# A change to a kernel

A Trainium2 kernel in raw Bass. Each change is traced through the code before it is run; then its result is given, and at the end why.

## The inputs

The reference program's inputs, by name, type and shape:

~~~text
x: float32 [3125, 256]
src: int32 [53125]
dst: int32 [53125]
edge_weight: float32 [53125]
L0_gnn_weight_l: float32 [256, 256]
L0_gnn_bias_l: float32 [256]
L0_gnn_weight_r: float32 [256, 256]
L0_gnn_bias_r: float32 [256]
L0_ffn_gate_w: float32 [256, 8]
L0_ffn_gate_b: float32 [8]
L0_ffn_w1: float32 [8, 256, 1024]
L0_ffn_b1: float32 [8, 1024]
L0_ffn_w2: float32 [8, 1024, 256]
L0_ffn_b2: float32 [8, 256]
~~~

## The kernel

This version passes the check below. Parts that the changes do not touch are left out, as marked.

~~~python
import concourse.bass as bass
from concourse import mybir
from contextlib import ExitStack
P = 128
N_NODES, D, F_HID, N_EXP = 3125, 256, 1024, 8
N_EDGES = 53125
KD = D // P
KF = F_HID // P
NB = -(-N_NODES // P)
LAST = N_NODES - (NB - 1) * P
EP = 125
EC = N_EDGES // EP
SC = 5
CC = EC // SC
UN = 5
NG = NB // UN
PIECE = CC // NG
HALVES = ((0, (PIECE + 1) // 2), ((PIECE + 1) // 2, PIECE))
CAP = 512
NJ = CAP // P
SHORT = -(-NJ * LAST // P)
SHIFT = (NJ - SHORT) * P
REC = 6
ROUNDS = -(-(EP * CC + SHIFT) // CAP)
LW = NB * REC
SLOTS = 489
# ... lines 27 to 39 stand in the diff
    ACT = mybir.ActivationFunctionType
    AX = mybir.AxisListType
    ctx = ExitStack()
    def sb(name, shape, dt):
        return ctx.enter_context(nc.sbuf_tensor(name, shape, dt))
# ... lines 45 to 52 left out
    def sem(name):
        return ctx.enter_context(nc.semaphore(name))
    with ctx:
        ident = sb("ident", [P, P], f32)
        before = sb("before", [EP, EP], bf16)
        upto = sb("upto", [P, P], bf16)
        ones = sb("ones", [P, P], bf16)
# ... lines 60 to 63 left out
        iota_i = sb("iota_i", [P, CAP], i32)
        iota_rank = sb("iota_rank", [P, CAP], f16)
        rev = sb("rev", [P, N_EXP], f32)
# ... lines 67 to 74 stand in the diff
        gb = sb("gb", [1, N_EXP], f32)
        b1_rows = sb("b1_rows", [N_EXP * KF, P], f32)
        b1_cols = sb("b1_cols", [P, N_EXP * KF], f32)
        b2_all = sb("b2_all", [P, N_EXP, D], f32)
# ... lines 79 to 86 left out
        acc = nodes[:, :].rearrange("p (n d) -> p n d", d=D)
        z_sb = nodes[:, 2 * KF * D:2 * KF * D + NT * D].rearrange("p (t d) -> p t d", d=D)
        early = region("early", 2 * NB * D)
        parts = {}
        def place(name, at, words, dt=f32):
            parts[name] = (at, at + words)
            assert at + words <= 2 * NB * D
            return early[:, at:at + words] if dt == f32 else placed(name, "early", at, words, dt)
# ... lines 95 to 101 stand in the diff
        odd = place("odd", parts["xnT"][1], 6 * D).bitcast(i32).rearrange("p (i t d) -> p i t d", i=3, t=2)
        stats = sb("stats", [P, UN, 6], f32)
        moments = sb("moments", [P, NB, 2], f32)
        rstd = sb("rstd", [P, NB, 1], f32)
        moments2 = sb("moments2", [P, UN, 2], f32)
        rstd2 = sb("rstd2", [P, UN, 1], f32)
        xn = sb("xn", [P, UN, D], f32)
        xt = sb("xt", [P, UN, D], f32)
        xr = xn
# ... lines 111 to 117 stand in the diff
        rank_top = sb("rank_top", [EP, 1], f32)
        rank_new = sb("rank_new", [1, 1], f32)
        rank_run = sb("rank_run", [1, 1], f32)
        rank_max = sb("rank_max", [1, 1], i32)
# ... lines 122 to 132 left out
        t_dst = sb("t_dst", [P, (SC + 1) * NB * NJ], u32)
        tmp_dst = sb("tmp_dst", [P, NJ, NB], f32)
        t_src = sb("t_src", [P, (SC + 1) * NB * NJ], f32)
# ... lines 136 to 150 stand in the diff
            return ps_sort[:, i, :] if i < 4 else bank[i - 4][:, :]
        HL = (4, 5, 6, 4, 5)
        AG = (4, 5, 6, 4, 5)
        TP = (0, 1, 2, 3, 0)
# ... lines 155 to 170 stand in the diff
        R = {n: sem("more_" + n) for n in ("rank_ready row_ready sort_used sort_done table_ready idx_ready hot_ready "
# ... lines 172 to 179 stand in the diff
            eng.wait_ge(semaphore, value)
            eng.sem_inc(S["passed"], 1)
        def record_rows(eng, s, g, c0, c1):
# ... lines 183 to 188 left out
        def more_rounds(eng, free, body):
            eng.wait_ge(S["max_ready"], SC)
            largest = eng.value_load(rank_max[0:1, 0:1], min_val=0, max_val=EP * CC + SHIFT)
            with eng.If(largest > CAP):
                eng.wait_ge(S["calm"], 1)
                for name, n in free:
                    eng.sem_inc(R[name], n)
# ... lines 196 to 204 left out
        def _(sp):
# ... lines 206 to 210 left out
            for rows, edge in ((e_src, src), (e_dst, dst), (e_w, edge_weight)):
                sp.dma_start(rows[:, :], edge.rearrange("(p c) -> p c", c=EC)).then_inc(S["edges_in"], 16)
            for g in range(1, NG):
                load_x(g)
            sp.wait_ge(S["consts2"], 1)
            sp.dma_start(acc[0:LAST, NB - 1, :], x[(NB - 1) * P:N_NODES, :]).then_inc(s_x[NG - 1], 16)
            for k in range(KD):
                sp.dma_start(wlr[:, k, D:2 * D], weight_r[k * P:(k + 1) * P, :]).then_inc(S["more_in"], 16)
            sp.dma_start(bias[:, 0, :], bias_l[None, :]).then_inc(S["more_in"], 16)
            sp.dma_start(bias[:, 1, :], bias_r[None, :]).then_inc(S["more_in"], 16)
            sp.dma_start(gw[:, :, :], gate_w.rearrange("(k p) e -> p k e", p=P)).then_inc(S["more_in"], 16)
            sp.dma_start(gb[:, :], gate_b[None, :]).then_inc(S["more_in"], 16)
            sp.dma_start(b1_rows[:, :], b1.rearrange("e (f p) -> (e f) p", p=P)).then_inc(S["more_in"], 16)
            with sp.Fori(0, NG) as g:
                sp.wait_ge(S["h_evac"], g * UN + 2 * UN)
                sp.dma_start(h_rows[bass.ds(g * (UN * P), UN * P), :].rearrange("(n p) d -> p n d", p=P),
                             h_sb[:, bass.ds(g * UN, UN), :]).then_inc(S["h_stored"], 16)
# ... lines 228 to 236 stand in the diff
            def load_w1(e):
                sp.dma_start(w1_raw.rearrange("p (k f) -> p k f", k=KD),
                             w1[bass.ds(e, 1)].rearrange("a (k p) f -> p (a k) f", p=P)).then_inc(S["w1_in"], 16)
            def load_w2(e):
                sp.dma_start(w2_raw.rearrange("p (f d) -> p f d", f=KF),
# ... lines 242 to 273 stand in the diff
            pool.memset(ident[:, :], 0.0)
            pool.memset(before[:, :], 1.0)
            pool.memset(upto[:, :], 1.0)
            pool.iota(iota_block[:, :], pattern=[[1, NB]], base=0, channel_multiplier=0,
                      allow_small_or_imprecise_dtypes=True)
            pool.iota(iota_node[:, :], pattern=[[1, P]], base=0, channel_multiplier=0,
                      allow_small_or_imprecise_dtypes=True)
# ... lines 281 to 286 stand in the diff
            pool.memset(ones_row[:, :], 1.0)
            pool.memset(run[:, :], 1.0)
            pool.memset(fills[:, 0, :], 0.0)
# ... lines 290 to 294 left out
            pool.affine_select(out=ident[:, :], in_=ident[:, :], compare_op=ALU.not_equal, fill=1.0,
                               base=0, pattern=[[-1, P]], channel_multiplier=1)
            pool.affine_select(out=before[:, :], in_=before[:, :], compare_op=ALU.is_gt, fill=0.0,
# ... lines 298 to 305 stand in the diff
            pool.tensor_copy(rec[:, :, 3], e_w[:, :])
            pool.drain()
            pool.tensor_tensor(w_rest, e_w[:, :], rec[:, :, 3], ALU.subtract)
# ... lines 309 to 313 left out
            def rows(g):
# ... lines 315 to 322 left out
            def gathers(Q, n, us=range(UN), short=False):
                for u in us:
                    after(pool, Q["idx_ready"], n * UN + (u + 1))
                    for j in range(SHORT if short and u == UN - 1 else NJ):
# ... lines 327 to 342 stand in the diff
                    gathers(S, g + s * NG)
                gathers(S, s * NG + (NG - 1), short=True)
            def more(s, k):
# ... lines 346 to 365 stand in the diff
                                   w1_parts[:, 0, :, :].rearrange("p k f -> p (k f)").bitcast(f32), ALU.subtract
                                   ).then_inc(S["w1_split"], 1)
            def split_w2(e, s):
                after(pool, S["w2_hi"], e + 1)
# ... lines 370 to 396 stand in the diff
                for s in range(2):
                    expert(2 * q + (1 + s), 1 - s)
# ... lines 399 to 404 stand in the diff
                act.dma_start(wlr[:, k, 0:D], weight_l[k * P:(k + 1) * P, :]).then_inc(S["w_in"], 16)
            act.sem_inc(S["xt_ready"], UN)
            act.sem_inc(S["h_evac"], UN)
# ... lines 408 to 411 left out
            for g in range(NG):
                for t in range(g * UN, (g + 1) * UN):
                    act.wait_ge(S["tp_ready"], UN + t + 1)
                    act.activation(xT[:, t, :], b(TP[t % UN])[:, 0:D], ACT.Copy).then_inc(S["xt_ready"], 1)
# ... lines 416 to 449 left out
            act.wait_ge(S["table_ready"], SC)
            for u in range(UN):
                copy_idx(S, (SC - 1) * NG, (SC - 1) * NG, u)
            def exponent(g):
                act.wait_ge(S["lmax_ready"], g + 1)
                act.activation(sm[:, 1, :, :], sm[:, 0, :, :], ACT.Exp).then_inc(S["exp_ready"], 1)
            def turned(g, u):
                act.wait_ge(S["tp2_ready"], g * UN + (u + 1))
# ... lines 458 to 478 stand in the diff
                act.wait_ge(S["hl_ready"], 8 * e + KF)
                act.activation(w1_parts[:, 0, :, :].rearrange("p k f -> p (k f)"), w1_raw, ACT.Copy
                               ).then_inc(S["w1_hi"], 1)
            def round_w2(e, s, again=True):
                act.wait_ge(S["w2_in"], 16 * e + 16)
                if again:
                    act.wait_ge(S["y_ready"], 2 * e - 2)
                act.activation(w2_parts[s][:, 0, :, :].rearrange("p f d -> p (f d)"), w2_raw, ACT.Copy
                               ).then_inc(S["w2_hi"], 1)
# ... lines 488 to 493 stand in the diff
                    act.wait_ge(S["tpe_ready"], 2 * e + (2 * KD + k + 1))
                    act.activation(xnT[:, 0, k, :], b(k), ACT.Copy).then_inc(S["xn_hi"], 1)
            def hidden(e):
                for f in range(KF):
                    act.wait_ge(S["hl_ready"], 8 * e + (KF + f + 1))
                    act.wait_ge(S["hid_split"], 8 * e + (f + 1))
                    bias_f = b1_cols[:, bass.ds(8 * e + f, 1)]
                    act.activation(hid[:, 0, f, 0:EVEN], b(UP[f])[:, 0:EVEN], ACT.Relu, bias=bias_f)
# ... lines 502 to 507 stand in the diff
                round_w2(e + 1, 1 - s, again)
            rows_hi(0)
            expert(0, 0, again=False)
# ... lines 511 to 515 left out
        def _(pe):
            pe.sem_inc(S["agg_done"], UN)
            pe.sem_inc(S["tp_ready"], UN)
            pe.sem_inc(S["hp_ready"], UN)
            pe.sem_inc(S["hl_ready"], KF)
            pe.sem_inc(S["tpe_ready"], 2 * KD)
            pe.sem_inc(S["sort_used"], 2)
            pe.sem_inc(S["lg_ready"], UN)
            pe.wait_ge(S["const"], 1)
            pe.wait_ge(S["w_in"], 16 * KD)
            def project(g):
                for u in range(UN):
# ... lines 528 to 530 left out
                    for k in range(KD):
                        last = pe.transpose(b(TP[u])[:, k * P:(k + 1) * P], xn[:, u, k * P:(k + 1) * P], ident[:, :])
                    last.then_inc(S["tp_ready"], 1)
                for u in range(UN):
# ... lines 535 to 537 left out
                    for k in range(KD):
                        last = pe.matmul(b(HL[u])[:, 0:D], lhsT=xT[:, t, k * P:(k + 1) * P],
                                         rhs=wlr[:, k, 0:D], start=(k == 0), stop=(k == KD - 1))
                    last.then_inc(S["hp_ready"], 1)
            def base(s):
# ... lines 543 to 549 left out
            def close_sort(Q):
                for j in range(NJ):
                    last = pe.matmul(ps_sort[:, j, 0:LW], lhsT=zero_bf[0:EP, 0:P], rhs=zero_bf[0:EP, 0:LW],
                                     start=False, stop=True)
                last.then_inc(Q["sort_done"], 1)
            def sort_piece(Q, m):
                for i, (c0, c1) in enumerate(HALVES):
                    pe.wait_ge(Q["row_ready"], 2 * m + (i + 1))
                    for c in range(c0, c1):
                        pe.wait_ge(Q["rank_ready"], m * PIECE + (c + 1))
                        for j in range(NJ):
                            last = pe.matmul(ps_sort[:, j, 0:LW], lhsT=at_rank[:, c, j * P:(j + 1) * P],
                                             rhs=at_blk[:, c, :], start=False, stop=False)
                    last.then_inc(Q["sort_used"], 1)
            def aggregate(Q, n, us=range(UN), own=False, at=None, short=False):
                for u in us:
# ... lines 566 to 581 left out
                    for j in range(tiles):
                        last = pe.matmul(b(AG[u])[:, 0:D], lhsT=hot[:, u * NJ + j, :],
# ... lines 584 to 629 left out
            def turn(g, d, u):
                pe.wait_ge(S["x2_ready"], g * UN + (u + 1))
# ... lines 632 to 638 stand in the diff
                for k in range(KD):
                    pe.matmul(LG[d][:, u, :], lhsT=xt[:, u, k * P:(k + 1) * P], rhs=gw[:, k, :],
# ... lines 641 to 660 stand in the diff
                        logits(g, d, u - 2)
# ... lines 662 to 684 stand in the diff
                pe.wait_ge(S["w1_split"], e + 1)
                pe.wait_ge(S["xn_split"], 2 * e + 4)
                for f in range(KF):
                    pe.wait_ge(S["relu_done"], 8 * e + used(UP, f))
                    for k in range(KD):
                        last = split_product(b(UP[f])[:, 0:EVEN], lambda i: w1_parts[:, i, k, f * P:(f + 1) * P],
                                             lambda i: xnT[:, i, k, 0:EVEN], k == 0, k == KD - 1)
                    last.then_inc(S["hl_ready"], 1)
            def down(e, s, h):
                pe.wait_ge(S["w2_split"], e + 1)
                pe.wait_ge(S["y_read"], 2 * e + (h + 1))
                for i in range(2):
                    t = 2 * h + i
                    for f in range(KF):
                        if t == 0:
                            pe.wait_ge(S["hid_split"], 8 * e + (f + 3))
                        last = split_product(b(DOWN[h])[:, i * D:(i + 1) * D],
# ... lines 702 to 704 left out
            def expert(e, s):
                up(e)
                turn_rows(e + 1, 1 - s)
                for h in range(2):
                    down(e, s, h)
# ... lines 710 to 718 left out
        def _(dve):
            dve.sem_inc(S["acc_added"], UN)
            dve.sem_inc(S["xt2_ready"], UN)
            dve.sem_inc(S["xn_split"], 2)
# ... lines 723 to 731 stand in the diff
            countT = count[:, :].rearrange("p (b c) -> p b c", c=CC)
            def block_hot(s):
                dve.tensor_tensor(blkT, blk[:, None, bass.ds(s * CC, CC)].broadcast_to([EP, NB, CC]),
# ... lines 735 to 836 left out
            for i, (data, op, by) in enumerate(((e_src, ALU.logical_shift_right, 7), (e_src, ALU.bitwise_and, 127),
                                                (e_dst, ALU.logical_shift_right, 4), (e_dst, ALU.bitwise_and, 15))):
                last = dve.tensor_scalar(e_bits[:, i, :], data[:, :], by, None, op)
            last.then_inc(S["bits_ready"], 1)
            normalize(0)
            spread(1)
# ... lines 843 to 848 stand in the diff
            block_hot(0)
            dve.sem_inc(S["block_ready"], 1)
# ... lines 851 to 882 left out
            def more(s, k):
# ... lines 884 to 899 left out
                dve.sem_inc(R["swept"], 1)
            more_rounds(dve, (("acc_added", UN),), more)
            dve.sem_inc(S["tail_ready"], 1)
            def smv(i):
                return sm[:, i, :, :]
# ... lines 905 to 918 stand in the diff
                dve.tensor_reduce(MAXL, LG[d], AX.X, ALU.max)
                dve.drain()
                dve.tensor_tensor(smv(0), LG[d], wide(MAXL), ALU.subtract).then_inc(S["lmax_ready"], 1)
# ... lines 922 to 932 stand in the diff
                dve.tensor_tensor(smv(3), smv(3), rev5, ALU.mult)
                dve.drain()
                dve.tensor_reduce(TOP, smv(3), AX.X, ALU.max)
# ... lines 936 to 1051 stand in the diff
_INS = ['x', 'src', 'dst', 'edge_weight', 'L0_gnn_weight_l', 'L0_gnn_bias_l', 'L0_gnn_weight_r', 'L0_gnn_bias_r',
        'L0_ffn_gate_w', 'L0_ffn_gate_b', 'L0_ffn_w1', 'L0_ffn_b1', 'L0_ffn_w2', 'L0_ffn_b2']
def kernel(**inputs):
# ... lines 1055 to 1059 left out
    arrays, args = {}, []
    for name in _INS:
        a = _np.ascontiguousarray(inputs[name])
# ... lines 1063 to 1070 stand in the diff
~~~

## The check

Each version is built for the chip and then run in the instruction-level simulator with its race detector on. The run must end, and the outputs must be finite and agree with the reference within bounds. A version can fail by a data race, a semaphore race, a deadlock, NaN or inf, wrong values, a read of memory that it has not written, or a refusal by the build. The simulator fills memory that was never written with NaN and refuses most reads of bytes that still belong to an earlier tile. The race detector takes semaphore waits and drains, with what follows from them, as order. Queue order serves between TensorE's matmuls and transposes, except in the row-tile case below; on another engine it does not order a compute instruction's write after an earlier compute instruction's read, whatever the distance. It also counts as data races, when nothing orders them, two engines on one PSUM bank and 32-partition quadrant, reads included; two matmuls from different row tiles of one tiling mode into one bank and quadrant; and two Pool instructions in which different Q7 cores both read or both write the same 16 partitions, the cores being counted from each operand's start partition. A wait on an engine's compute instruction covers its earlier compute instructions. Most reads of SBUF or PSUM bytes last written under another tensor's name are refused, padding included.

## Change 1, to the kernel above

~~~diff
--- before.py
+++ after.py
@@ -27,13 +27,14 @@
 EVEN = SLOTS + SLOTS % 2
 ROWS_E = 512
 NT = ROWS_E // P
-ROW = 2 * D + 2
+SEAT = 5
+SW = N_EXP * SEAT
 EPS = 1e-5
 FLT_MAX = 3.4028234663852886e38
 FAR = 65536.0
 assert EP * EC == N_EDGES and SC * CC == EC and NG * PIECE == CC and NG * UN == NB
 def graph_moe(nc, x, src, dst, edge_weight, weight_l, bias_l, weight_r, bias_r,
-              gate_w, gate_b, w1, b1, w2, b2, h_rows, dispatch, out):
+              gate_w, gate_b, w1, b1, w2, b2, h_rows, norm_rows, out):
     f32, f32r, bf16, f16 = mybir.dt.float32, mybir.dt.float32r, mybir.dt.bfloat16, mybir.dt.float16
     i32, u32 = mybir.dt.int32, mybir.dt.uint32
     ALU = mybir.AluOpType
@@ -67,8 +68,9 @@
         token1 = sb("token1", [P, NB], f32)
         valid = sb("valid", [P, NB], f32)
         fills = sb("fills", [P, 3, D], f32)
-        zero_row = sb("zero_row", [P, ROW], f32)
-        zero_bf = sb("zero_bf", [P, LW], bf16)
+        token_i = sb("token_i", [P, 3, NB], i32)
+        token_parts = sb("token_parts", [P, NB, 2], bf16)
+        zero_bf = sb("zero_bf", [P, max(LW, NT * SW)], bf16)
         wlr = sb("wlr", [P, KD, 2 * D], f32)
         bias = sb("bias", [1, 2, D], f32)
         gw = sb("gw", [P, KD, N_EXP], f32)
@@ -95,7 +97,9 @@
         xT = place("xT", 0, NB * D).rearrange("p (n d) -> p n d", d=D)
         h_sb = place("h", NB * D, NB * D).rearrange("p (n d) -> p n d", d=D)
         hot = place("hot", NB * D, UN * NJ * P).rearrange("p (n m) -> p n m", m=P)
-        drow = place("drow", 0, 2 * UN * ROW).rearrange("p (s u w) -> p s u w", s=2, w=ROW)
+        norm = place("norm", 0, 2 * UN * D).rearrange("p (s u d) -> p s u d", s=2, d=D)
+        at_place = place("at_place", parts["hot"][1], UN * ROWS_E // 2).bitcast(bf16).rearrange(
+            "p (u r) -> p u r", u=UN)
         full = place("full", 0, 2 * ROWS_E).rearrange("p (i t) -> p i t", i=2)
         hid = place("hid", parts["full"][1], 2 * KF * ROWS_E, f32r).rearrange("p (i f t) -> p i f t", i=2, f=KF)
         xnT = place("xnT", parts["hid"][1], 2 * KD * ROWS_E, f32r).rearrange("p (i k t) -> p i k t", i=2, k=KD)
@@ -111,7 +115,7 @@
         e_src = sb("e_src", [EP, EC], i32)
         e_dst = sb("e_dst", [EP, EC], i32)
         e_w = sb("e_w", [EP, EC], f32)
-        landed = sb("landed", [P, max(UN * NJ * D, 2 * NT * ROW)], f32)
+        landed = sb("landed", [P, UN * NJ * D], f32)
         fetched = landed[:, 0:UN * NJ * D].rearrange("p (n d) -> p n d", d=D)
         e_bits = landed[0:EP, 0:4 * EC].bitcast(i32).rearrange("p (i c) -> p i c", i=4)
         w_rest = landed[0:EP, 4 * EC:5 * EC]
@@ -136,15 +140,22 @@
         t_w = sb("t_w", [P, (SC + 1) * NB * NJ], f32)
         idx = sb("idx", [P, UN, NJ], u32)
         sm = sb("sm", [P, 8, UN, N_EXP], f32)
-        sc1 = sb("sc1", [P, 8, UN], f32)
+        sc1 = sb("sc1", [P, 5, UN], f32)
         hot_e = sb("hot_e", [P, UN, N_EXP], bf16)
         hot_sum = sb("hot_sum", [P, N_EXP], bf16)
         hot_new = sb("hot_new", [P, N_EXP], f32)
-        slot = sb("slot", [P, UN], u32)
-        xs_norm = landed[:, 0:2 * NT * D].rearrange("p (s t w) -> p s t w", s=2, t=NT)
-        xs = landed[:, 2 * NT * D:2 * NT * ROW].rearrange("p (s t w) -> p s t w", s=2, t=NT)
-        tok = sb("tok", [P, 2, NT], u32)
-        tok_f = sb("tok_f", [P, 2, NT], f32)
+        entry = sb("entry", [P, UN, SEAT], bf16)
+        entry_rest = sb("entry_rest", [P, UN], f32)
+        entries = sb("entries", [P, UN, SW], bf16)
+        seat_token = sb("seat_token", [P, N_EXP, NT], f32)
+        seat_tmp = sb("seat_tmp", [P, N_EXP, NT], f32)
+        seat_prob = sb("seat_prob", [P, N_EXP, NT], f32)
+        seat_from = sb("seat_from", [P, N_EXP, NT], u32)
+        seat_to = sb("seat_to", [P, N_EXP, NT], u32)
+        xs = landed[:, 0:2 * NT * D].rearrange("p (s t d) -> p s t d", s=2, t=NT)
+        row_from = sb("row_from", [P, 2, NT], u32)
+        row_to = sb("row_to", [P, 2, NT], u32)
+        prob = sb("prob", [P, 2, NT], f32)
         bank = [pb(f"bank{i}", [P, 512]) for i in range(4, 8)]
         ps_sort = pb("ps_sort", [P, 4, 512])
         def b(i):
@@ -155,16 +166,17 @@
         TP2 = (0, 1, 0, 1, 0)
         UP, DOWN = (2, 3, 6, 7, 2, 3, 6, 7), (4, 5)
         LG = [b(i)[:, 0:UN * N_EXP].rearrange("p (u e) -> p u e", e=N_EXP) for i in (2, 7)]
-        POS = b(3)[:, 0:UN * N_EXP].rearrange("p (u e) -> p u e", e=N_EXP)
+        POS = [b(i)[:, UN * N_EXP:2 * UN * N_EXP].rearrange("p (u e) -> p u e", e=N_EXP) for i in (2, 7)]
+        SEATS = b(3)[:, 0:NT * SW]
         def used(banks, u):
             n = len(banks)
             return next(v for v in range(n + u - 1, -1, -1) if banks[v % n] == banks[u]) + 1
         names = ("const passed consts2 edges_in w_in x_in bits_ready parts_ready wparts_ready total_ready base_ready "
                  "var_ready std_ready xn_ready tp_ready xt_ready hp_ready h_evac h_stored mom_ready calm block_ready row_ready xr_ready tail_ready "
                  "blk_ready rank_ready sort_used sort_done table_ready idx_ready hot_ready agg_done "
-                 "acc_added zeroed x2_ready x1_copied tp2_ready xt2_ready lg_ready lmax_ready exp_ready "
-                 "hote_ready pos_ready slot_ready drow_free dispatched x1_out "
-                 "xs_free tpe_ready xn_hi xn_split hl_ready relu_done hid_split y_ready y_read z_ready z_free w1_in w2_in w1_hi w2_hi w1_split w2_split more_in b2_in b1_t b1_ready "
+                 "acc_added x2_ready tp2_ready xt2_ready lg_ready lmax_ready exp_ready "
+                 "hote_ready pos_ready place_ready seat_done seats_ready from_ready row_from_ready rows_stored x1_out "
+                 "tpe_ready xn_hi xn_split hl_ready relu_done hid_split y_ready y_read z_ready w1_in w2_in w1_hi w2_hi w1_split w2_split more_in b2_in b1_t b1_ready "
                  "top_ready top_t max_ready").split()
         S = {n: sem(n) for n in names}
         S["fetch"] = [sem(f"fetch{u}") for u in range(UN)]
@@ -172,8 +184,6 @@
                                            "agg_done acc_added swept").split()}
         R["fetch"] = [sem(f"more_fetch{u}") for u in range(UN)]
         s_x = [sem(f"x_in{g}") for g in range(NG)]
-        s_disp = [sem(f"disp{u}") for u in range(UN)]
-        s_norm = [sem(f"norm_in{i}") for i in range(2)]
         s_xs = [sem(f"xs_in{i}") for i in range(2)]
         s_out = [sem(f"out_tile{t}") for t in range(NT)]
         def after(eng, semaphore, value):
@@ -228,9 +238,6 @@
             sp.dma_start(b2_all[:, :, :].rearrange("p e d -> p (e d)"),
                          b2.rearrange("e d -> (e d)")[None, :].broadcast_to([P, N_EXP * D])
                          ).then_inc(S["b2_in"], 16)
-            sp.wait_ge(S["zeroed"], 1)
-            sp.dma_start(dispatch.rearrange("(n p) w -> p n w", p=P),
-                         zero_row[:, None, :].broadcast_to([P, N_EXP * NT, ROW])).then_inc(S["dispatched"], 16)
             sp.wait_ge(S["table_ready"], SC)
             sp.wait_ge(S["max_ready"], SC)
             sp.wait_ge(S["tail_ready"], 1)
@@ -242,32 +249,19 @@
                              w2[bass.ds(e, 1)].rearrange("a (f p) d -> p (a f) d", p=P)).then_inc(S["w2_in"], 16)
             load_w1(0)
             load_w2(0)
+            for g in range(NG):
+                sp.wait_ge(S["x2_ready"], (g + 1) * UN)
+                sp.dma_start(norm_rows[g * UN * P:(g + 1) * UN * P, :].rearrange("(n p) d -> p n d", p=P),
+                             norm[:, g % 2, :, :]).then_inc(S["rows_stored"], 16)
             sp.wait_ge(S["acc_added"], SC * NB + UN)
             sp.dma_start(out[0:(NB - 1) * P, :].rearrange("(n p) d -> p n d", p=P), acc[:, 0:NB - 1, :]
                          ).then_inc(S["x1_out"], 16)
             sp.dma_start(out[(NB - 1) * P:N_NODES, :], acc[0:LAST, NB - 1, :]).then_inc(S["x1_out"], 16)
-            def rows_of(e):
-                return dispatch[bass.ds(e * ROWS_E, ROWS_E), :].rearrange("(t p) w -> p t w", p=P)
-            def load_norm(e, s):
-                sp.wait_ge(S["tpe_ready"], 2 * e + 2)
-                sp.dma_start(xs_norm[:, s, :, :], rows_of(e)[:, :, 0:D]).then_inc(s_norm[s], 16)
-            def load_rest(e, s):
-                sp.wait_ge(S["xs_free"], e + 1)
-                sp.dma_start(xs[:, s, :, :], rows_of(e)[:, :, D:]).then_inc(s_xs[s], 16)
-            sp.wait_ge(S["drow_free"], NG + 2)
-            load_norm(0, 0)
-            load_rest(0, 0)
-            def following(e, s):
-                load_norm(e + 1, 1 - s)
+            with sp.Fori(0, N_EXP - 1) as e:
                 sp.wait_ge(S["w1_split"], e + 1)
                 load_w1(e + 1)
                 sp.wait_ge(S["w2_split"], e + 1)
                 load_w2(e + 1)
-                load_rest(e + 1, 1 - s)
-            following(0, 0)
-            with sp.Fori(0, (N_EXP - 2) // 2) as q:
-                for s in range(2):
-                    following(2 * q + (1 + s), 1 - s)
         @block.gpsimd
         def _(pool):
             pool.memset(acc[:, NB - 1, :], 0.0).then_inc(S["consts2"], 1)
@@ -281,6 +275,7 @@
             pool.iota(iota_i[:, :], pattern=[[1, CAP]], base=1, channel_multiplier=0)
             pool.iota(rev[:, :], pattern=[[-1, N_EXP]], base=N_EXP, channel_multiplier=0,
                       allow_small_or_imprecise_dtypes=True)
+            pool.iota(token_i[:, 0, :], pattern=[[P, NB]], base=1, channel_multiplier=1)
             pool.iota(token1[:, :], pattern=[[P, NB]], base=1, channel_multiplier=1,
                       allow_small_or_imprecise_dtypes=True)
             pool.memset(ones[:, :], 1.0)
@@ -298,8 +293,6 @@
                                base=0, pattern=[[1, EP]], channel_multiplier=-1)
             pool.affine_select(out=upto[:, :], in_=upto[:, :], compare_op=ALU.is_ge, fill=0.0,
                                base=0, pattern=[[1, P]], channel_multiplier=-1)
-            pool.drain()
-            pool.memset(zero_row[:, :], 0.0).then_inc(S["zeroed"], 1)
             pool.drain()
             pool.sem_inc(S["const"], 1)
             pool.wait_ge(S["edges_in"], 48)
@@ -327,16 +320,6 @@
                         pool.indirect_dma_start(
                             fetched[:, u * NJ + j, :], None, h_rows,
                             bass.IndirectOffsetOnAxis(ap=idx[:, u, j:j + 1], axis=0)).then_inc(Q["fetch"][u], 16)
-            def scatters(g, d):
-                for u in range(UN):
-                    after(pool, S["slot_ready"], g + 1)
-                    pool.indirect_dma_start(
-                        dispatch, bass.IndirectOffsetOnAxis(ap=slot[:, u:u + 1], axis=0), drow[:, d, u, :], None,
-                        bounds_check=N_EXP * ROWS_E - 1, oob_is_err=False).then_inc(s_disp[u], 16)
-            def scattered(g):
-                for u in range(UN):
-                    after(pool, s_disp[u], (g + 1) * 16)
-                pool.sem_inc(S["drow_free"], 1)
             pool.wait_ge(S["h_stored"], NG * 16)
             with pool.Fori(0, SC - 1) as s:
                 with pool.Fori(0, NG - 1) as g:
@@ -346,20 +329,9 @@
                 with pool.Fori(0, NG) as g:
                     gathers(R, k * NG + g)
             more_rounds(pool, (), more)
-            gathers(S, (SC - 1) * NG)
-            pool.wait_ge(S["dispatched"], 16)
-            def route(g, d, later=True):
-                gathers(S, g + (SC - 1) * NG, range(1, UN), short=not later)
-                scatters(g - 1, 1 - d)
-                if later:
-                    gathers(S, g + ((SC - 1) * NG + 1), range(0, 1))
-                scattered(g - 1)
-            gathers(S, (SC - 1) * NG + 1, range(0, 1))
-            with pool.Fori(0, (NG - 3) // 2) as q:
-                for i in range(2):
-                    route(2 * q + (1 + i), 1 - i)
-            route(NG - 2, 1)
-            route(NG - 1, 0, later=False)
+            with pool.Fori(0, NG - 1) as g:
+                gathers(S, g + (SC - 1) * NG)
+            gathers(S, SC * NG - 1, short=True)
             def split_w1(e):
                 after(pool, S["w1_hi"], e + 1)
                 pool.tensor_tensor(w1_parts[:, 1, :, :].rearrange("p k f -> p (k f)"), w1_raw,
@@ -370,27 +342,33 @@
                 pool.tensor_tensor(w2_parts[s][:, 1, :, :].rearrange("p f d -> p (f d)"), w2_raw,
                                    w2_parts[s][:, 0, :, :].rearrange("p f d -> p (f d)").bitcast(f32), ALU.subtract
                                    ).then_inc(S["w2_split"], 1)
+            def fetch_rows(e, s):
+                after(pool, S["row_from_ready"], e + 1)
+                after(pool, S["tpe_ready"], 2 * e + 2)
+                for t in range(NT):
+                    pool.indirect_dma_start(
+                        xs[:, s, t, :], None, norm_rows,
+                        bass.IndirectOffsetOnAxis(ap=row_from[:, s, t:t + 1], axis=0)).then_inc(s_xs[s], 16)
             split_w1(0)
             split_w2(0, 0)
-            scatters(NG - 1, 0)
-            scattered(NG - 1)
+            pool.wait_ge(S["rows_stored"], 16 * NG)
+            fetch_rows(0, 0)
             pool.wait_ge(S["x1_out"], 32)
             def send(e, s, h):
                 after(pool, S["z_ready"], 2 * e + (h + 1))
                 for t in (2 * h, 2 * h + 1):
                     rows = P if t < NT - 1 else SLOTS - (NT - 1) * P
                     pool.indirect_dma_start(
-                        out, bass.IndirectOffsetOnAxis(ap=tok[0:rows, s, t:t + 1], axis=0),
+                        out, bass.IndirectOffsetOnAxis(ap=row_to[0:rows, s, t:t + 1], axis=0),
                         z_sb[0:rows, t, :], None,
                         bounds_check=N_NODES - 1, oob_is_err=False, compute_op=ALU.add).then_inc(s_out[t], 16)
-                for t in (2 * h, 2 * h + 1):
-                    after(pool, s_out[t], 16 * e + 16)
-                pool.sem_inc(S["z_free"], 1)
             def expert(e, s):
                 send(e - 1, 1 - s, 0)
                 split_w1(e + 1)
                 send(e - 1, 1 - s, 1)
                 split_w2(e + 1, 1 - s)
+                fetch_rows(e + 1, 1 - s)
+            fetch_rows(1, 1)
             split_w1(1)
             split_w2(1, 1)
             with pool.Fori(0, (N_EXP - 2) // 2) as q:
@@ -399,6 +377,8 @@
             for e in range(N_EXP - 2, N_EXP):
                 for h in range(2):
                     send(e, e % 2, h)
+            for t in range(NT):
+                pool.wait_ge(s_out[t], 16 * N_EXP)
         @block.scalar
         def _(act):
             for k in range(KD):
@@ -458,21 +438,16 @@
                 act.wait_ge(S["lg_ready"], g * UN + (u + 1))
                 act.activation(xt[:, u, :], b(TP2[u])[:, 0:D], ACT.Copy).then_inc(S["xt2_ready"], 1)
             def route(g, d, later=True):
-                act.wait_ge(S["drow_free"], g + 1)
                 for u in range(UN):
                     if later:
                         copy_idx(S, g + ((SC - 1) * NG + 1), g + ((SC - 1) * NG + 1), u)
-                    act.wait_ge(S["acc_added"], g * UN + ((SC - 1) * NB + UN + u + 1))
-                    act.activation(drow[:, d, u, D:2 * D], acc[:, g * UN + u, :], ACT.Copy).then_inc(S["x1_copied"], 1)
                     if u > 0:
                         turned(g, u - 1)
                     root(g * UN + (NG + u), rstd2[:, u, :])
                 turned(g, UN - 1)
                 exponent(g)
-            route(0, 0)
-            with act.Fori(0, (NG - 3) // 2) as q:
-                for i in range(2):
-                    route(2 * q + (1 + i), 1 - i)
+            for g in range(NG - 2):
+                route(g, g % 2)
             route(NG - 2, 1)
             def round_w1(e):
                 act.wait_ge(S["w1_in"], 16 * e + 16)
@@ -488,6 +463,14 @@
             round_w1(0)
             round_w2(0, 0, again=False)
             route(NG - 1, 0, later=False)
+            def row_index(e, s, again=True):
+                if again:
+                    act.wait_ge(s_xs[s], 32 * (e - s))
+                act.activation(row_from[:, s, :], seat_from[:, bass.ds(e, 1), :], ACT.Copy
+                               ).then_inc(S["row_from_ready"], 1)
+            act.wait_ge(S["from_ready"], 1)
+            row_index(0, 0, again=False)
+            row_index(1, 1, again=False)
             act.wait_ge(S["x1_out"], 32)
             def rows_hi(e):
                 for k in range(KD):
@@ -502,6 +485,8 @@
                     act.activation(full[:, f % 2, 0:EVEN], b(UP[f])[:, 0:EVEN], ACT.Relu, bias=bias_f
                                    ).then_inc(S["relu_done"], 1)
             def expert(e, s, again=True):
+                if again:
+                    row_index(e + 1, 1 - s)
                 hidden(e)
                 round_w1(e + 1)
                 rows_hi(e + 1)
@@ -632,7 +617,7 @@
                 pe.wait_ge(S["xt2_ready"], g * UN + used(TP2, u))
                 for k in range(KD):
                     last = pe.transpose(b(TP2[u])[:, k * P:(k + 1) * P],
-                                        drow[:, d, u, k * P:(k + 1) * P], ident[:, :])
+                                        norm[:, d, u, k * P:(k + 1) * P], ident[:, :])
                 last.then_inc(S["tp2_ready"], 1)
             def logits(g, d, u):
                 pe.wait_ge(S["xt2_ready"], g * UN + (UN + u + 1))
@@ -641,20 +626,31 @@
                               start=(k == 0), stop=False)
                 pe.matmul(LG[d][:, u, :], lhsT=ones_row[:, :], rhs=gb[:, :], start=False, stop=True
                           ).then_inc(S["lg_ready"], 1)
-            def position(g):
+            def position(g, d):
                 pe.wait_ge(S["hote_ready"], g + 1)
                 for u in range(UN):
-                    pe.matmul(POS[:, u, :], lhsT=ones[:, :], rhs=hot_sum[:, :], start=True, stop=False)
+                    pe.matmul(POS[d][:, u, :], lhsT=ones[:, :], rhs=hot_sum[:, :], start=True, stop=False)
                     for v in range(u):
-                        pe.matmul(POS[:, u, :], lhsT=ones[:, :], rhs=hot_e[:, v, :], start=False, stop=False)
-                    last = pe.matmul(POS[:, u, :], lhsT=upto[:, :], rhs=hot_e[:, u, :], start=False, stop=True)
+                        pe.matmul(POS[d][:, u, :], lhsT=ones[:, :], rhs=hot_e[:, v, :], start=False, stop=False)
+                    last = pe.matmul(POS[d][:, u, :], lhsT=upto[:, :], rhs=hot_e[:, u, :], start=False, stop=True)
                 last.then_inc(S["pos_ready"], 1)
+            def seats(g):
+                pe.wait_ge(S["place_ready"], g + 1)
+                for u in range(UN):
+                    for j in range(NT):
+                        last = pe.matmul(SEATS[:, j * SW:(j + 1) * SW], lhsT=at_place[:, u, j * P:(j + 1) * P],
+                                         rhs=entries[:, u, :], start=False, stop=False)
+                last.then_inc(S["seat_done"], 1)
+            def no_seats(start, stop):
+                return pe.matmul(SEATS, lhsT=zero_bf[:, 0:P], rhs=zero_bf[:, 0:NT * SW], start=start, stop=stop)
             def route(g, d, before=True, short=False):
                 n = g + (SC - 1) * NG
                 for u in range(UN):
                     aggregate(S, n, (u,), at=(SC - 1, g), short=short)
                     if u == 0 and before:
-                        position(g - 1)
+                        position(g - 1, 1 - d)
+                    if u == 1 and before:
+                        seats(g - 1)
                     if u > 0:
                         turn(g, d, u - 1)
                     if u > 1:
@@ -662,23 +658,22 @@
                 logits(g, d, UN - 2)
                 turn(g, d, UN - 1)
                 logits(g, d, UN - 1)
-            route(0, 0, before=False)
-            with pe.Fori(0, (NG - 3) // 2) as q:
-                for i in range(2):
-                    route(2 * q + (1 + i), 1 - i)
-            route(NG - 2, 1)
-            route(NG - 1, 0, short=True)
-            position(NG - 1)
+            no_seats(True, False)
+            for g in range(NG):
+                route(g, g % 2, before=(g > 0), short=(g == NG - 1))
+            position(NG - 1, 0)
+            seats(NG - 1)
+            no_seats(False, True).then_inc(S["seats_ready"], 1)
             def split_product(outp, left, right, first, last):
                 pe.matmul(outp, lhsT=left(0), rhs=right(0), start=first, stop=False)
                 pe.matmul(outp, lhsT=left(0), rhs=right(1), start=False, stop=False)
                 return pe.matmul(outp, lhsT=left(1), rhs=right(0), start=False, stop=last)
             def turn_rows(e, s):
-                pe.wait_ge(s_norm[s], 8 * (e - s) + 16)
+                pe.wait_ge(s_xs[s], 32 * (e - s) + 64)
                 pe.wait_ge(S["xn_split"], 2 * e + 2)
                 for k in range(KD):
                     for t in range(NT):
-                        last = pe.transpose(b(k)[:, t * P:(t + 1) * P], xs_norm[:, s, t, k * P:(k + 1) * P],
+                        last = pe.transpose(b(k)[:, t * P:(t + 1) * P], xs[:, s, t, k * P:(k + 1) * P],
                                             ident[:, :])
                     last.then_inc(S["tpe_ready"], 1)
             def up(e):
@@ -723,9 +718,6 @@
             dve.sem_inc(S["relu_done"], KF)
             dve.sem_inc(S["hid_split"], 2)
             dve.sem_inc(S["y_read"], 2)
-            dve.sem_inc(S["xs_free"], 2)
-            dve.sem_inc(S["z_free"], 2)
-            dve.sem_inc(S["drow_free"], 2)
             dve.memset(zero_bf[:, :], 0.0)
             dve.memset(rank_run[:, :], 0.0)
             blkT = in_blk[:, :].rearrange("p (b c) -> p b c", c=CC)
@@ -843,6 +835,10 @@
             dve.wait_ge(S["const"], 1)
             dve.tensor_copy(iota_rank[:, :], iota_i[:, :])
             dve.tensor_scalar(valid[:, :], token1[:, :], float(N_NODES), None, ALU.is_le)
+            dve.tensor_scalar(token_i[:, 1, :], token_i[:, 0, :], 4, None, ALU.logical_shift_right)
+            dve.tensor_scalar(token_i[:, 2, :], token_i[:, 0, :], 15, None, ALU.bitwise_and)
+            dve.drain()
+            dve.tensor_copy(token_parts[:, :, :].rearrange("p n i -> p i n"), token_i[:, 1:3, :])
             normalize(1)
             spread(2)
             dve.wait_ge(S["parts_ready"], 1)
@@ -905,14 +901,14 @@
             def wide(ap):
                 return ap[:, :, None].broadcast_to([P, UN, N_EXP])
             rev5 = rev[:, None, :].broadcast_to([P, UN, N_EXP])
-            MAXL, SUM, RCP, PRB, TOP, PLACE, OVER, AT = (sc1[:, i, :] for i in range(8))
+            MAXL, SUM, PRB, TOP, PLACE = (sc1[:, i, :] for i in range(5))
             def block(g, d, u, later):
                 n = g + (SC - 1) * NG
                 add_and_next(n, g, (u,), later)
                 dve.drain()
                 moment([acc[:, g * UN + u, :]], moments2[:, u:u + 1, :], rstd2[:, u:u + 1, :])
                 invert(g * UN + (NG + u), rstd2[:, u, :])
-                dve.tensor_scalar(drow[:, d, u, 0:D], acc[:, g * UN + u, :], moments2[:, u, 0:1],
+                dve.tensor_scalar(norm[:, d, u, :], acc[:, g * UN + u, :], moments2[:, u, 0:1],
                                   rstd2[:, u, :], ALU.subtract, ALU.mult).then_inc(S["x2_ready"], 1)
             def choose(g, d):
                 dve.wait_ge(S["lg_ready"], g * UN + 2 * UN)
@@ -922,11 +918,9 @@
                 dve.wait_ge(S["exp_ready"], g + 1)
                 dve.tensor_reduce(SUM, smv(1), AX.X, ALU.add)
                 dve.drain()
-                dve.reciprocal(RCP, SUM)
-                dve.drain()
-                dve.tensor_tensor(smv(2), smv(1), wide(RCP), ALU.mult)
-                dve.drain()
-                dve.tensor_reduce(PRB, smv(2), AX.X, ALU.max)
+                dve.reciprocal(PRB, SUM)
+                dve.drain()
+                dve.tensor_tensor(smv(2), smv(1), wide(PRB), ALU.mult)
                 dve.drain()
                 dve.tensor_tensor(smv(3), smv(2), wide(PRB), ALU.is_equal)
                 dve.drain()
@@ -936,116 +930,132 @@
                 dve.drain()
                 dve.tensor_tensor(smv(4), rev5, wide(TOP), ALU.is_equal)
                 dve.drain()
-                dve.tensor_tensor(smv(4), smv(4), wide(valid[:, bass.ds(g * UN, UN)]), ALU.mult)
-                dve.drain()
-                dve.tensor_copy(hot_e[:, :, :], smv(4)).then_inc(S["hote_ready"], 1)
+                dve.tensor_tensor(hot_e[:, :, :], smv(4), wide(valid[:, g * UN:(g + 1) * UN]), ALU.mult
+                                  ).then_inc(S["hote_ready"], 1)
             def queue(g, d):
+                dve.drain()
+                dve.tensor_copy(entry[:, :, 0:2], token_parts[:, g * UN:(g + 1) * UN, :])
+                dve.tensor_copy(entry[:, :, 2], PRB)
+                dve.drain()
+                dve.tensor_tensor(entry_rest[:, :], PRB, entry[:, :, 2], ALU.subtract)
+                dve.drain()
+                dve.tensor_copy(entry[:, :, 3], entry_rest[:, :])
+                dve.drain()
+                dve.tensor_tensor(entry[:, :, 4], entry_rest[:, :], entry[:, :, 3], ALU.subtract)
                 dve.wait_ge(S["pos_ready"], g + 1)
-                dve.tensor_tensor(smv(5), POS, smv(4), ALU.mult)
-                dve.tensor_reduce(hot_new[:, :], smv(4).rearrange("p u e -> p e u"), AX.X, ALU.add)
+                dve.tensor_tensor(smv(5), POS[d], hot_e[:, :, :], ALU.mult)
+                dve.tensor_reduce(hot_new[:, :], hot_e[:, :, :].rearrange("p u e -> p e u"), AX.X, ALU.add)
                 dve.drain()
                 dve.tensor_tensor(hot_sum[:, :], hot_sum[:, :], hot_new[:, :], ALU.add)
                 dve.tensor_reduce(PLACE, smv(5), AX.X, ALU.add)
-                dve.tensor_scalar(AT, TOP, -float(ROWS_E), float(N_EXP * ROWS_E - 1), ALU.mult, ALU.add)
-                dve.drain()
-                dve.tensor_tensor(AT, AT, PLACE, ALU.add)
-                dve.tensor_scalar(OVER, PLACE, float(SLOTS), FAR, ALU.is_gt, ALU.mult)
-                dve.tensor_scalar(SUM, PLACE, 0.5, FAR, ALU.is_lt, ALU.mult)
-                dve.drain()
-                dve.tensor_tensor(AT, AT, OVER, ALU.add)
-                dve.tensor_copy(drow[:, d, :, 2 * D], PRB)
-                dve.tensor_copy(drow[:, d, :, 2 * D + 1], token1[:, bass.ds(g * UN, UN)])
-                dve.drain()
-                after(dve, S["drow_free"], g + 2)
-                dve.tensor_tensor(slot[:, :], AT, SUM, ALU.add)
-                dve.drain()
-                dve.wait_ge(S["x1_copied"], g * UN + UN)
-                dve.sem_inc(S["slot_ready"], 1)
+                if g > 0:
+                    dve.wait_ge(S["seat_done"], g)
+                dve.tensor_tensor(entries[:, :, :].rearrange("p u (e i) -> p u e i", i=SEAT),
+                                  hot_e[:, :, :, None].broadcast_to([P, UN, N_EXP, SEAT]),
+                                  entry[:, :, None, :].broadcast_to([P, UN, N_EXP, SEAT]), ALU.mult)
+                dve.drain()
+                for u in range(UN):
+                    last = dve.tensor_scalar(at_place[:, u, :], iota_rank[:, 0:ROWS_E], PLACE[:, u:u + 1], None,
+                                             ALU.is_equal)
+                last.then_inc(S["place_ready"], 1)
             def route(g, d, before=True, later=True):
                 if before:
                     choose(g - 1, 1 - d)
                     queue(g - 1, 1 - d)
-                after(dve, S["drow_free"], g + 1)
+                if g > 1:
+                    dve.wait_ge(S["rows_stored"], 16 * (g - 1))
                 for u in range(UN):
                     block(g, d, u, later)
-            route(0, 0, before=False)
-            with dve.Fori(0, (NG - 3) // 2) as q:
-                for i in range(2):
-                    route(2 * q + (1 + i), 1 - i)
-            route(NG - 2, 1)
-            route(NG - 1, 0, later=False)
+            for g in range(NG):
+                route(g, g % 2, before=(g > 0), later=(g < NG - 1))
             choose(NG - 1, 0)
             queue(NG - 1, 0)
+            def seat(i):
+                return SEATS.rearrange("p (t e i) -> p e t i", e=N_EXP, i=SEAT)[:, :, :, i]
+            dve.wait_ge(S["seats_ready"], 1)
+            dve.tensor_scalar(seat_tmp[:, :, :], seat(0), 16.0, None, ALU.mult)
+            dve.drain()
+            dve.tensor_tensor(seat_token[:, :, :], seat_tmp[:, :, :], seat(1), ALU.add)
+            dve.drain()
+            dve.tensor_scalar(seat_from[:, :, :], seat_token[:, :, :], -1.0, 0.0, ALU.add, ALU.max
+                              ).then_inc(S["from_ready"], 1)
+            dve.tensor_scalar(seat_tmp[:, :, :], seat_token[:, :, :], 0.5, FAR, ALU.is_lt, ALU.mult)
+            dve.tensor_copy(seat_prob[:, :, :], seat(2))
+            dve.drain()
+            dve.scalar_tensor_tensor(out=seat_to[:, :, :], in0=seat_tmp[:, :, :], scalar=-1.0,
+                                     in1=seat_token[:, :, :], op0=ALU.add, op1=ALU.add)
+            for i in (3, 4):
+                dve.tensor_tensor(seat_prob[:, :, :], seat_prob[:, :, :], seat(i), ALU.add)
+                dve.drain()
             dve.wait_ge(S["b2_in"], 16)
-            dve.wait_ge(S["drow_free"], NG + 2)
+            dve.wait_ge(S["rows_stored"], 16 * NG)
             dve.wait_ge(S["x1_out"], 32)
             for i in range(2):
-                dve.tensor_copy(hid[:, i, :, EVEN:], fills[:, 0, None, EVEN - ROWS_E:].broadcast_to([P, KF, ROWS_E - EVEN]))
+                dve.tensor_copy(hid[:, i, :, EVEN:],
+                                fills[:, 0, None, EVEN - ROWS_E:].broadcast_to([P, KF, ROWS_E - EVEN]))
             dve.drain()
+            STEPS = 7
             def rows_rest(e):
                 for k in range(KD):
                     dve.wait_ge(S["xn_hi"], 2 * e + (k + 1))
                     dve.tensor_tensor(xnT[:, 1, k, :], b(k), xnT[:, 0, k, :].bitcast(f32), ALU.subtract
                                       ).then_inc(S["xn_split"], 1)
             def tokens(e, s):
-                dve.wait_ge(s_xs[s], 8 * (e - s) + 16)
-                dve.tensor_scalar(tok_f[:, s, :], xs[:, s, :, D + 1], 0.5, FAR, ALU.is_lt, ALU.mult)
-                dve.drain()
-                dve.scalar_tensor_tensor(out=tok_f[:, s, :], in0=tok_f[:, s, :], scalar=-1.0,
-                                         in1=xs[:, s, :, D + 1], op0=ALU.add, op1=ALU.add)
-                dve.drain()
-                dve.tensor_copy(tok[:, s, :], tok_f[:, s, :])
-            def output(e, s, h, step):
+                dve.tensor_copy(row_to[:, s, :], seat_to[:, bass.ds(e, 1), :])
+                dve.tensor_copy(prob[:, s, :], seat_prob[:, bass.ds(e, 1), :])
+                dve.drain()
+            def output(e, s, h, step, again=True):
                 z = z_sb[:, 2 * h:2 * h + 2, :]
                 if step == 0:
-                    dve.wait_ge(S["z_free"], 2 * e + (h + 1))
+                    if again:
+                        for t in (2 * h, 2 * h + 1):
+                            dve.wait_ge(s_out[t], 16 * e)
                     dve.wait_ge(S["y_ready"], 2 * e + (h + 1))
                     dve.tensor_tensor(z, b(DOWN[h])[:, :].rearrange("p (t d) -> p t d", d=D),
                                       b2_all[:, bass.ds(e, 1), :].broadcast_to([P, 2, D]), ALU.add
                                       ).then_inc(S["y_read"], 1)
                 elif step == 1:
                     for t in range(2 * h, 2 * h + 2):
-                        dve.tensor_scalar(z_sb[:, t, :], z_sb[:, t, :], xs[:, s, t, D:D + 1], None, ALU.mult)
+                        dve.tensor_scalar(z_sb[:, t, :], z_sb[:, t, :], prob[:, s, t:t + 1], None, ALU.mult)
                 elif step == 2:
                     dve.tensor_tensor(odd[:, 0, :, :], z, z, ALU.not_equal)
                 elif step == 3:
                     dve.tensor_scalar(odd[:, 1, :, :], z, FLT_MAX, None, ALU.is_gt)
                     dve.tensor_scalar(odd[:, 2, :, :], z, -FLT_MAX, None, ALU.is_lt)
-                elif step < 7:
+                else:
                     i = step - 4
-                    dve.copy_predicated(z, odd[:, i, :, :], fills[:, i, None, :].broadcast_to([P, 2, D]))
-                else:
-                    dve.tensor_scalar(z, z, 1.0, None, ALU.mult).then_inc(S["z_ready"], 1)
-            def hidden_rest(e, s, before=True):
+                    last = dve.copy_predicated(z, odd[:, i, :, :], fills[:, i, None, :].broadcast_to([P, 2, D]))
+                    if i == 2:
+                        last.then_inc(S["z_ready"], 1)
+            def hidden_rest(e, s, before=True, again=True):
                 if before:
-                    output(e - 1, 1 - s, 1, 0)
+                    output(e - 1, 1 - s, 1, 0, again)
                 for f in range(KF):
                     dve.wait_ge(S["relu_done"], 8 * e + (KF + f + 1))
                     dve.tensor_tensor(hid[:, 1, f, 0:EVEN], full[:, f % 2, 0:EVEN],
                                       hid[:, 0, f, 0:EVEN].bitcast(f32), ALU.subtract).then_inc(S["hid_split"], 1)
-                    if before and f < KF - 1:
+                    if before and f + 1 < STEPS:
                         dve.drain()
                         output(e - 1, 1 - s, 1, f + 1)
-                if before:
+            def first_tiles(e, s, again=True):
+                tokens(e, s)
+                for step in range(STEPS):
+                    output(e, s, 0, step, again)
                     dve.drain()
-                    dve.sem_inc(S["xs_free"], 1)
-            def first_tiles(e, s):
-                tokens(e, s)
-                for step in range(8):
-                    output(e, s, 0, step)
-                    dve.drain()
-            def expert(e, s):
+            def expert(e, s, again=True):
                 rows_rest(e)
-                first_tiles(e - 1, 1 - s)
-                hidden_rest(e, s)
+                first_tiles(e - 1, 1 - s, again)
+                hidden_rest(e, s, again=again)
             rows_rest(0)
             hidden_rest(0, 0, before=False)
-            with dve.Fori(0, (N_EXP - 2) // 2) as q:
+            expert(1, 1, again=False)
+            expert(2, 0)
+            with dve.Fori(1, (N_EXP - 2) // 2) as q:
                 for s in range(2):
                     expert(2 * q + (1 + s), 1 - s)
             expert(N_EXP - 1, 1)
             first_tiles(N_EXP - 1, 1)
-            for step in range(8):
+            for step in range(STEPS):
                 output(N_EXP - 1, 1, 1, step)
                 dve.drain()
     return nc
@@ -1063,8 +1073,8 @@
         arrays[f"in_{name}_dram"] = a
         args.append(nc.dram_tensor(f"in_{name}_dram", a.shape, _mybir.dt.from_np(a.dtype), kind="ExternalInput").ap())
     h_rows = nc.dram_tensor("h_rows", (NB * P, D), _mybir.dt.float32, kind="Internal").ap()
-    dispatch = nc.dram_tensor("dispatch", (N_EXP * ROWS_E, ROW), _mybir.dt.float32, kind="Internal").ap()
+    norm_rows = nc.dram_tensor("norm_rows", (NB * P, D), _mybir.dt.float32, kind="Internal").ap()
     out = nc.dram_tensor("out_0_dram", (N_NODES, D), _mybir.dt.float32, kind="ExternalOutput").ap()
-    graph_moe(nc, *args, h_rows, dispatch, out)
+    graph_moe(nc, *args, h_rows, norm_rows, out)
     r = _run(nc, [arrays], core_ids=[0])
     return r.results[0]["out_0_dram"]
~~~

### Trace

1. The diff, hunk by hunk.
 - Constants: `ROW` goes; `SEAT = 5` and `SW = 40` arrive. DRAM `dispatch` becomes `norm_rows`.
 - Constants in SBUF: `zero_row` goes; `token_i` and `token_parts` arrive; `zero_bf` widens to 160 columns.
 - Early region: `drow` becomes `norm` at words 0 to 2560; `at_place` starts at the end of `hot`.
 - `landed` loses its `max`; its size stays. `entry`, `entries`, `seat_*`, `row_from`, `row_to` and `prob` arrive; `xs` is two slots of 1024 words.
 - PSUM: `POS` moves into the banks of `LG` (2 and 7) at columns 40 to 79; `SEATS` is bank 3, columns 0 to 159.
 - Semaphores: `zeroed`, `x1_copied`, `drow_free`, `dispatched`, `xs_free`, `z_free`, `slot_ready`, `s_disp` and `s_norm` go; `place_ready`, `seat_done`, `seats_ready`, `from_ready`, `row_from_ready` and `rows_stored` arrive.
 - SP: stores `norm` per group; no longer loads expert rows, only weights.
 - Pool: scatters go; `fetch_rows` gathers `norm_rows` into `xs`; the `s_out` waits move to DVE.
 - Act: `row_index` copies `seat_from` into `row_from`.
 - PE: `position`, `seats`, `no_seats`; `turn_rows` waits on `s_xs`.
 - DVE: entries, placement, seat decoding, shorter output steps.

2. Region sums. `hot` runs from 6400 for 20*128 = 2560 words, so it ends at 8960. `at_place` takes 5*512/2 = 1280 words and ends at 10240, below 2*25*256 = 12800. `SEATS` is 160 fp32 columns, inside one bank. These fit.

3. Does `norm` get overwritten while SP reads it? DVE in route g > 1 waits `rows_stored` at 16*(g-1), which covers stores 0 to g-2, and g-2 used the same slot. PE reads the slot in `turn`; `choose(g - 1)` waits on the logits of group g-1, so g-2's turns are past. Closed by those two waits.

4. Does sharing a bank between `LG[d]` and `POS[d]` break a group? `position(g - 1, 1 - d)` opens after `hote_ready`, which follows DVE's reads of those logits. The next logits into that bank are in route g+1 and wait through `xt2_ready` on work after `queue(g)`, hence after DVE's read of `POS`. Each POS column set opens and finishes before the next opens. Closed.

5. Seats. `no_seats(True, False)` sets the written bits over 160 columns with zero, and each `seats` call accumulates with start=False. A token's place is 1-based and matched against `iota_rank`, based at 1, so it lands on one row. Token id 3125 splits into 195 and 5, both exact in bf16. The probability goes as three bf16 parts. An empty seat gives `seat_to` = 65536 - 1 = 65535, outside `bounds_check`, and `seat_from` = max(-1, 0) = 0. Places 490 to 512 exist but the last tile sends only 489 - 384 = 105 rows. The values hold.

6. Is bank 3 free of DVE reads of the sort tables when `no_seats(True, False)` issues? The waits just before it on PE stand in lines left out, so this stays undecided.

7. `s_out` counts. DVE's step 0 for expert e waits `s_out[t]` at 16*e, the sends of experts 0 to e-1, then rewrites z. Expert 0 is skipped with `again=False`; expert 7 waits 112. Pool ends at 128. The reuse of `z_sb` is covered.

8. `s_xs` counts. One fetch adds 4*16 = 64. `turn_rows(e, s)` waits 32*(e-s)+64: e=0 gives 64, e=1 gives 64, e=2 gives 128, e=7 gives 256. `row_index(2, 0)` waits 64 on slot 0, so fetch 0 has finished reading `row_from`. `fetch_rows(e)` waits `tpe_ready` at 2e+2; with the seed 4 and 2 per turn, this means turns up to e-2. The counts are right; the order of issue remains.

9. Order of issue for the first experts on Pool: `split_w1(0)`, `split_w2(0, 0)`, `fetch_rows(0, 0)`, the `x1_out` wait, `fetch_rows(1, 1)`, `split_w1(1)`, `split_w2(1, 1)`. Then expert(1,1): `send(0, 0, 0)`, `split_w1(2)`, `send(0, 0, 1)`, `split_w2(2, 0)`, `fetch_rows(2, 0)`. So the fetch for expert 2 stands behind `split_w2(2, 0)`, whose first line is `after(pool, S["w2_hi"], e + 1)`, that is w2_hi >= 3.

10. Who gives w2_hi its third count? Act: `round_w2(0, 0, again=False)` gives 1, `expert(0, 0, again=False)` gives 2 by `round_w2(e + 1, 1 - s, again)`, and expert(1,1) gives 3. Act's body is `row_index(2, 0)`, `hidden(1)`, `round_w1(2)`, `rows_hi(2)`, then `round_w2(2, 0)`. The third count stands behind `rows_hi(2)`.

11. What does `rows_hi(2)` wait for? `act.wait_ge(S["tpe_ready"], 2 * e + (2 * KD + k + 1))` with e=2, KD=2, k=0 is 9. `tpe_ready` has seed 4, turn 0 makes 6, turn 1 makes 8. The ninth count comes only from `turn_rows(2, 0)`.

12. What does `turn_rows(2, 0)` wait for? PE's expert(1) runs `up(1)` then `turn_rows(2, 0)`, with `pe.wait_ge(S["xs"...])` in the form `s_xs[s], 32 * (e - s) + 64` = 128. Fetch 0 has given 64. The other 64 come only from `fetch_rows(2, 0)`, queued on Pool behind `split_w2(2, 0)`.

13. The quotation in step 12 is corrected: the line is `pe.wait_ge(s_xs[s], 32 * (e - s) + 64)`. The ring is: Pool at w2_hi >= 3, needing Act; Act at tpe_ready >= 9, needing PE; PE at s_xs[0] >= 128, needing Pool.

14. Could an escape exist? Pool's `after` is a blocking wait followed by `sem_inc`. The only printed increments of `w2_hi` are in `round_w2`; a seed would let Pool subtract before the rounding was written. Before the change SP loaded the normalized rows with `load_norm`, issued first in `following`, so no Pool wait for w2_hi >= 3 stood ahead of the rows of expert 2. Moving the load behind `split_w2` creates the ring.

15. Is the start of expert 1 reachable? `turn_rows(1, 1)` needs `fetch_rows(1, 1)`, issued before `split_w1(1)`, with `row_from_ready` at 2 from the two early `row_index` calls. Expert 0 therefore proceeds and the stop comes at expert 1.

16. Index copies mix `[P, 1, NT]` with `[P, NT]` views of equal element count; the Trainium skill does not say how the builder takes these. The bank 3 question of step 6 is a possibility only. The ring of steps 9 to 13 holds on every schedule, so the forecast is a run that stops with Pool, Act and PE waiting on each other.

Verdict before the run: it deadlocks (chance of passing: 3 in 100).

### Result

The version failed with a semaphore race.

~~~text
SemaphoreRace: DVE (I-7673) waits for semaphore $147 rows_stored >= 16, which can be met by SP (I-108) (incremented it to 16) and also by SP (I-110) (incremented it to 32): on hardware the wait may pass after either.
~~~

## Trying a fix

DVE (I-7673) wants `rows_stored` >= 16: the wait `16 * (g - 1)` of route 2, for store 0. Incrementing SP (I-108) reaches 16 and SP (I-110) 32; these are stores 0 and 1. Store 1 waits only for `x2_ready` 10, which route 1 gives before DVE's wait, and never for store 0. Being ordered after neither, its partial counts can help meet 16 while store 0 still reads `norm`; step 3 missed that. The new store loop set this off. Ordering each store behind the previous one on SP cures every such wait at once. Stores 2 and 3 have the same gap. Separately, the ring of steps 9 to 13 holds: `fetch_rows(2, 0)` must precede `split_w2(2, 0)`. It is moved to the head of Pool's `expert`.

~~~diff
--- before.py
+++ after.py
@@ -252,4 +252,6 @@
             for g in range(NG):
                 sp.wait_ge(S["x2_ready"], (g + 1) * UN)
+                if g > 0:
+                    sp.wait_ge(S["rows_stored"], 16 * g)
                 sp.dma_start(norm_rows[g * UN * P:(g + 1) * UN * P, :].rearrange("(n p) d -> p n d", p=P),
                              norm[:, g % 2, :, :]).then_inc(S["rows_stored"], 16)
@@ -364,9 +366,9 @@
                         bounds_check=N_NODES - 1, oob_is_err=False, compute_op=ALU.add).then_inc(s_out[t], 16)
             def expert(e, s):
+                fetch_rows(e + 1, 1 - s)
                 send(e - 1, 1 - s, 0)
                 split_w1(e + 1)
                 send(e - 1, 1 - s, 1)
                 split_w2(e + 1, 1 - s)
-                fetch_rows(e + 1, 1 - s)
             fetch_rows(1, 1)
             split_w1(1)
~~~

Store g now starts after stores 0 to g-1 have landed, so every increment past a DVE wait follows the counted ones. The moved fetch needs `row_from_ready` e+2, given at the head of Act's `expert(e)`, and `tpe_ready` 2e+4, reached by turn e-1; neither needs Pool's later work, so the ring opens. `s_xs` counts stay. The remaining risk is a fault hidden so far: bank 3 at `no_seats`, or the shapes of the index copies. Chance of passing: 77 in 100.

The patched version passed the check.

The pass confirms that the two edits together are enough for the check; neither was tried alone, and no run showed the ring. The patched version was not run on a chip. It cures the race on `rows_stored` and gives up the overlap of one store of `norm` with the next. Stores 2 and 3 are covered by the same SP wait. Bank 3 at `no_seats` and the index copies raised no fault.

## Why change 1 failed

The rule is in the Trainium skill's DMA page: two DMAs in flight on one semaphore can fill each other's count. On a chip, DVE could then rewrite slot 0 under the read, and wrong rows could reach `norm_rows` (not run). Before, `scattered` waited on each `s_disp[u]` before the next group's scatters. For the ring: a queue must not hold work behind a wait that needs that work.

The trace in hindsight. Step 3 went wrong: "DVE in route g > 1 waits `rows_stored` at 16*(g-1), which covers stores 0 to g-2". It read a count as naming particular stores and never asked which stores could be in flight. The question to put to the SP loop was what its only wait, on `x2_ready`, leaves unordered.

Step 4 holds. `position(g - 1, 1 - d)` writes in the bank of group g-1, which next takes logits in route g+1, and the blocks of that route follow `queue(g)`.

Steps 9 to 13 found a second fault that the printed code supports. No run shows it, as the race was reported instead. The patched version lacks it, because `fetch_rows(e + 1, 1 - s)` now opens Pool's `expert`. The forecast of step 16 named that ring alone because step 3 had closed the earlier race.

To carry over. When one semaphore counts several DMAs, check for each wait below the full total whether a later DMA can already be issued before that wait passes and before the counted DMAs have finished; if so, the count does not show that the counted DMAs finished.
